# A change to a kernel

A Trainium2 kernel in raw Bass. Each change is traced through the code before it is run; then its result is given, and at the end why.

## The inputs

From the reference program:

~~~python
kernel_name = 'mk_macaron_d1_jaxref_r8_382a0a'
~~~

The reference program's inputs, by name, type and shape:

~~~text
L0_attn_x: float32 [1, 1024, 256]
L0_attn_Wq: float32 [256, 256]
L0_attn_Wk: float32 [256, 64]
L0_attn_Wv: float32 [256, 64]
L0_attn_Wo: float32 [256, 256]
L0_attn_bo: float32 [256]
L0_ffn_router_weight: float32 [8, 256]
L0_ffn_e_score_correction_bias: float32 [8]
L0_ffn_gate_w: float32 [8, 176, 256]
L0_ffn_up_w: float32 [8, 176, 256]
L0_ffn_down_w: float32 [8, 256, 176]
L0_ffn_shared_gate_w: float32 [352, 256]
L0_ffn_shared_up_w: float32 [352, 256]
L0_ffn_shared_down_w: float32 [256, 352]
~~~

## The kernel

This version passes the check below. Parts that the changes do not touch are left out, as marked.

~~~python
from contextlib import ExitStack
import concourse.bass as bass
from concourse import mybir
F32 = mybir.dt.float32
F32R = mybir.dt.float32r
BF16 = mybir.dt.bfloat16
I32 = mybir.dt.int32
ALU = mybir.AluOpType
ACT = mybir.ActivationFunctionType
AX_X = mybir.AxisListType.X
P = 128
T = 1024
TT = T // P
H = 256
HC = H // P
E = 8
NG = 4
I_MOE = 176
I_SHARED = 352
SH_BLOCKS = -(-I_SHARED // P)
RT_BLOCKS = E * I_MOE // P
BLOCKS = SH_BLOCKS + RT_BLOCKS
HALF = 512
STEPS = 2 * BLOCKS
LAST = BLOCKS - 2
GU = 4 * P
WB = GU + H
SCALE = 2.5
EPS = 1e-5
HEADS = 16
KV = 4
QG = HEADS // KV
D = 16
UNITS = TT * KV
QK_SCALE = 0.25
NEG = -1e30
GR = 2 * D
C_WQ = 0
C_WK = C_WQ + HC * QG * P
C_WV = C_WK + HC * P
C_WO = C_WV + HC * KV * D
C_RW = C_WO + QG * H
C_END = C_RW + HC * E
def macaron_kernel(nc, x_in, w_blocks, w_small, row_kind, router_bias, out_bias, out):
    with ExitStack() as ctx:
        def sb(name, shape, dt=F32, stack=ctx):
            return stack.enter_context(nc.sbuf_tensor(name, shape, dt))
        def sem(name):
            return ctx.enter_context(nc.semaphore(name))
        psum = ctx.enter_context(nc.psum_tensor("psum", [P, 8, 512], F32))
        bank = [psum[:, i, :] for i in range(8)]
        x = sb("x", [P, TT, H])
        xh = sb("xh", [P, HC, T], F32R)
# ... lines 54 to 61 left out
        zeros = sb("zeros", [P, 512], BF16)
# ... lines 63 to 66 left out
        kinds = sb("kinds", [P, 2])
        rbias = sb("rbias", [P, E])
        obias = sb("obias", [P, H])
        bst = sb("bst", [P, TT, 6])
        mv = sb("mv", [P, TT, 2])
        ve = sb("ve", [P, TT])
        lnv = sb("lnv", [P, TT])
        rs = sb("rs", [P, TT])
        nt = sb("nt", [P, 2, TT])
# ... lines 76 to 87 left out
            qs = sb("qs", [P, QG, T], F32R, attn_stack)
            qh = sb("qh", [P, 2, HALF], F32R, attn_stack)
            qb = sb("qb", [P, 2, HALF], F32, attn_stack)
# ... lines 91 to 95 left out
            vf = sb("vf", [P, TT + 1, KV, D], F32, attn_stack)
            vd = sb("vd", [P, TT, KV, D], F32, attn_stack)
            vc = sb("vc", [P, TT + 1, KV, GR], F32R, attn_stack)
            vdc = sb("vdc", [P, TT, KV, GR], F32R, attn_stack)
# ... lines 100 to 114 left out
        cw_dram = nc.dram_tensor("cw_dram", (TT * E, P), F32, kind="Internal").ap()
        s_x = [sem(f"s_x{k}") for k in range(2)]
        s_w = [sem(f"s_w{k}") for k in range(3)]
        s_small = sem("s_small")
        s_router = sem("s_router")
        s_rh = sem("s_rh")
        s_rl = sem("s_rl")
        s_const = sem("s_const")
        s_pool = sem("s_pool")
        s_ah = sem("s_ah")
        s_al = sem("s_al")
        s_dve = sem("s_dve")
        s_ve = sem("s_ve")
        s_ln = sem("s_ln")
        s_rs = sem("s_rs")
        s_xn = sem("s_xn")
        s_xt = sem("s_xt")
        s_xh = sem("s_xh")
        s_xl = sem("s_xl")
        s_lp = sem("s_lp")
# ... lines 135 to 153 left out
        s_down = sem("s_down")
        s_fin = sem("s_fin")
        s_xb = sem("s_xb")
        s_kp = sem("s_kp")
        s_kh = sem("s_kh")
        s_kl = sem("s_kl")
        s_vp = sem("s_vp")
        s_v = sem("s_v")
        s_qp = sem("s_qp")
        s_qh = sem("s_qh")
        s_qb = sem("s_qb")
        s_qs = sem("s_qs")
        s_pads = sem("s_pads")
        s_ring = [sem(f"s_ring{k}") for k in range(2)]
        s_qk = sem("s_qk")
        s_sel = sem("s_sel")
        s_nm = sem("s_nm")
        s_exp = sem("s_exp")
# ... lines 172 to 175 left out
        s_vz = sem("s_vz")
        s_vd = sem("s_vd")
        s_vch = sem("s_vch")
        s_vcl = sem("s_vcl")
        s_vr = [sem(f"s_vr{k}") for k in range(2)]
# ... lines 181 to 191 left out
        PAIRS = TT // 2
        block = ctx.enter_context(nc.Block())
        def small_part(k):
            return slice(k * C_RW // 3, (k + 1) * C_RW // 3)
# ... lines 196 to 199 left out
        def diagonal(v, k):
            return v[:, k, :].rearrange("p (g n) -> p g n", g=KV)[:, :, 0:GR]
# ... lines 202 to 209 left out
        def stage_of(b):
            return (b > 0) + (b > 4)
        N_CWB = [sum(len(expert_runs(b)) for b in range(RT_BLOCKS) if stage_of(b) == k) for k in range(3)]
        @block.sync
        def _(sp):
            x_tiles = x_in.rearrange("a (t p) h -> p (a t) h", p=P)
            sp.dma_start(x[:, 0:4, :], x_tiles[:, 0:4, :]).then_inc(s_x[0], 16)
            sp.dma_start(wraw[:, 0, :], w_blocks[:, 0, :]).then_inc(s_w[0], 16)
            sp.dma_start(x[:, 4:8, :], x_tiles[:, 4:8, :]).then_inc(s_x[1], 16)
            sp.dma_start(wraw[:, 1, :], w_blocks[:, 1, :]).then_inc(s_w[1], 16)
            sp.dma_start(wsm[:, C_RW:C_END], w_small[:, C_RW:C_END]).then_inc(s_router, 16)
            sp.dma_start(kinds[:], row_kind).then_inc(s_const, 16)
            sp.dma_start(rbias[:], router_bias.partition_broadcast(P)).then_inc(s_const, 16)
            sp.dma_start(obias[:], out_bias.partition_broadcast(P)).then_inc(s_const, 16)
            sp.dma_start(wsm[:, 0:C_RW], w_small[:, 0:C_RW]).then_inc(s_small, 16)
            for b in range(2, BLOCKS, 3):
                sp.dma_start(wraw[:, b:b + 3, :], w_blocks[:, b:b + 3, :]).then_inc(s_w[2], 16)
            def combine_weights(f):
                sp.wait_ge(s_cwc, f + 1)
                sp.dma_start(cw_dram, cwt[:]).then_inc(s_cwd, 16)
                sp.wait_ge(s_cwd, 16 * (f + 1))
                rows = cw_dram.rearrange("(e t) p -> e (t p)", e=E)
                for b in range(RT_BLOCKS):
                    if f == 0 and b == RT_BLOCKS - 3:
                        sp.wait_ge(s_al, 3)
                    for at, n, e in expert_runs(b):
                        sp.dma_start(cwb[at:at + n, b + 1, :], rows[e, :].partition_broadcast(n)).then_inc(s_cwb[stage_of(b)], 16)
            def to_places(i, k, first=False):
                if not first:
                    sp.wait_ge(s_qs, 2 * QG)
                    sp.wait_ge(s_kl, 2)
                    sp.wait_ge(s_qk, 4 * i - 4)
                alone = isinstance(i, int) and i == 0
                a = P if alone else 0
                w = slice(0, P) if alone else bass.ds(i * P - P, 2 * P)
                sp.dma_start(qring[:, k, :].rearrange("p (h q) -> p h q", h=QG).bitcast(F32), qs[:, :, bass.ds(i * P, P)].bitcast(F32)).then_inc(s_ring[k], 16)
                sp.dma_start(khring[:, k, a:2 * P].bitcast(F32), kh[:, w].bitcast(F32)).then_inc(s_ring[k], 16)
                sp.dma_start(klring[:, k, a:2 * P].bitcast(F32), kl[:, w].bitcast(F32)).then_inc(s_ring[k], 16)
                if not first:
                    sp.wait_ge(s_vcl, 4)
                    sp.wait_ge(s_av, 4 * i - 4)
                for dst, src in ((vprev, vc), (vdiff, vdc)):
                    v = src[:, bass.ds(i, 1), :, :].rearrange("p a g w -> p (a g) w")
                    sp.dma_start(diagonal(dst, k).bitcast(F32), v.bitcast(F32)).then_inc(s_vr[k], 16)
            combine_weights(0)
            sp.wait_ge(s_qs, QG)
            sp.wait_ge(s_kl, 1)
            sp.wait_ge(s_vcl, 2)
            to_places(0, 0, True)
            to_places(1, 1, True)
            with sp.Fori(1, TT // 2) as j:
                for k in range(2):
                    to_places(2 * j + k, k)
            combine_weights(1)
            out_tiles = out.rearrange("a (t p) h -> p (a t) h", p=P)
            for b in range(PAIRS):
                sp.wait_ge(s_fin, PAIRS + b + 1)
                sp.dma_start(out_tiles[:, 2 * b:2 * b + 2, :], x[:, 2 * b:2 * b + 2, :]).then_inc(s_out, 16)
            sp.wait_ge(s_out, 16 * PAIRS)
        @block.gpsimd
        def _(pool):
            pool.memset(ident[:], 0.0).then_inc(s_pool, 1)
            pool.memset(zeros[:], 0.0)
            pool.memset(negs[:, 0:P], 1.0 / 32)
            pool.memset(negs[:, P:2 * P], NEG)
            pool.memset(tie4[:], 1.0).then_inc(s_pool, 1)
            pool.memset(tie8[:], 1.0).then_inc(s_pool, 1)
            pool.wait_ge(s_pool, 3)
            pool.affine_select(out=ident[:], in_=ident[:], compare_op=ALU.not_equal, fill=1.0, base=0,
# ... lines 279 to 301 left out
            def low_parts(f):
                n = BLOCKS * f + 1
                low_gate_up(2, 0, n + 2)
                with pool.Fori(1, LAST // 2) as j:
                    for k in range(2):
                        low_gate_up(2 * j + k + 1, 1 - k, n + 2 * j + k + 1)
                        low_down(2 * j + k, k, n + 2 * j + k)
                low_gate_up(LAST + 1, 1, n + LAST + 1)
                low_down(LAST, 0, n + LAST)
                low_down(LAST + 1, 1, n + LAST + 1)
# ... lines 312 to 321 left out
            pool.memset(vf[:, 0, :, :], 0.0)
            pool.memset(vc[:, 0, :, :].bitcast(F32), 0.0).then_inc(s_vz, 1)
            pool.wait_ge(s_vz, 1)
            for h in range(2):
                a, z = h * TT // 2, (h + 1) * TT // 2
                pool.wait_ge(s_v, h + 1)
                pool.tensor_tensor(vd[:, a:z], vf[:, a + 1:z + 1, :, :], vf[:, a:z, :, :], ALU.subtract).then_inc(s_vd, 1)
                pool.wait_ge(s_vch, 2 * h + 1)
                pool.tensor_tensor(vc[:, a + 1:z + 1, :, D:GR], vf[:, a + 1:z + 1, :, :],
                                   vc[:, a + 1:z + 1, :, 0:D].bitcast(F32), ALU.subtract).then_inc(s_vcl, 1)
                pool.wait_ge(s_vch, 2 * h + 2)
                pool.tensor_tensor(vdc[:, a:z, :, D:GR], vd[:, a:z], vdc[:, a:z, :, 0:D].bitcast(F32),
                                   ALU.subtract).then_inc(s_vcl, 1)
# ... lines 335 to 346 left out
            def heads_low(i):
# ... lines 348 to 350 left out
                pool.tensor_tensor(ol[:], att[:], oh[:].bitcast(F32), ALU.subtract).then_inc(s_ol, 1)
                xs = x[:, i, :] if isinstance(i, int) else x[:, bass.ds(i, 1), :].rearrange("p a n -> p (a n)")
                pool.tensor_tensor(xs, xs, obias[:], ALU.add).then_inc(s_xb, 1)
            def unit_pair(j, first=False):
                for k in range(8):
# ... lines 356 to 359 left out
                    own_tile(j, k, first)
            unit_pair(0, True)
            with pool.Fori(1, TT // 2) as j:
                unit_pair(j)
            heads_low(TT - 1)
            low_parts(1)
        @block.scalar
        def _(act):
            def prep(p):
                if p:
                    act.preload_act_table_set("natural_log_exp_and_others")
                for h in range(2):
                    ts = slice(h * TT // 2, (h + 1) * TT // 2)
                    act.wait_ge(s_ve, 2 * p + h + 1)
                    act.activation(lnv[:, ts], ve[:, ts], ACT.Ln).then_inc(s_ln, 1)
                    act.wait_ge(s_ln, 4 * p + 2 * h + 1)
                    act.activation(rs[:, ts], lnv[:, ts], ACT.Exp, scale=-0.5).then_inc(s_ln, 1)
                    if p == 0 and h == 0:
                        first_blocks(0, 0)
                    for b in (2 * h, 2 * h + 1):
                        act.wait_ge(s_xt, PAIRS * p + b + 1)
                        act.activation(xh[:, :, 2 * P * b:2 * P * (b + 1)],
                                       bank[b].rearrange("p (c n) -> p c n", c=HC), ACT.Copy).then_inc(s_xh, 1)
            def high_gate_up(b, r, last):
                if last is not None:
                    act.wait_ge(s_u, last + 1)
                act.activation(wh[:, r, 0:GU], block_cols(b, 0, GU), ACT.Copy).then_inc(s_guh, 1)
            def high_down(b, r, last):
                if last is not None:
                    act.wait_ge(s_down, last + 1)
                act.activation(wh[:, r, GU:WB], block_cols(b, GU, WB), ACT.Copy).then_inc(s_dwh, 1)
            def half_step(f, j, k, first=False, last=False):
                s = STEPS * f + 4 * j + k
                act.wait_ge(s_g, s + 1)
                if not first:
                    act.wait_ge(s_hl, s - 3)
                act.activation(act_h[:, k, :], bank[4 + 2 * (k % 2)], ACT.Silu).then_inc(s_silu, 1)
                if first:
                    if k == 3:
                        high_gate_up(2, 0, s - 1)
                elif last:
                    if k == 0:
                        high_gate_up(LAST + 1, 1, s - 1)
                elif k % 2 == 0:
                    high_gate_up(2 * j + k // 2 + 1, (k // 2 + 1) % 2, s - 1)
                act.wait_ge(s_h, s + 1)
                if not first:
                    act.wait_ge(s_down, s - 3)
                act.activation(hh[:, k, :], act_h[:, k, :], ACT.Copy).then_inc(s_hh, 1)
                if last:
                    if k < 2:
                        high_down(LAST + k, k, s - 2)
                elif k % 2 == 0 and not first:
                    high_down(2 * j + k // 2, k // 2, s - 2)
            def first_blocks(f, b):
                if f == 0:
                    act.wait_ge(s_w[b], 16)
                high_gate_up(b, b, STEPS * f - 2 + b if f else None)
                high_down(b, b, STEPS * f - 2 + b if f else None)
            def ffn(f):
                def split_small(k):
                    if f == 0:
                        act.activation(ah[:, small_part(k)], wsm[:, small_part(k)], ACT.Copy).then_inc(s_ah, 1)
                half_step(f, 0, 0, first=True)
                if f == 0:
                    act.wait_ge(s_small, 16)
                split_small(0)
                half_step(f, 0, 1, first=True)
                split_small(1)
                act.wait_ge(s_logit, f + 1)
                act.activation(r8[:, 0, :], r8[:, 1, :], ACT.Exp, scale=-1.0).then_inc(s_er, 1)
                half_step(f, 0, 2, first=True)
                split_small(2)
                if f == 0:
                    act.wait_ge(s_w[2], 16 * 4)
                half_step(f, 0, 3, first=True)
                half_step(f, 1, 0)
                act.wait_ge(s_cwt, f + 1)
                act.activation(cwt[:], bank[7][0:TT * E, 0:P], ACT.Copy).then_inc(s_cwc, 1)
                for k in range(1, 4):
                    half_step(f, 1, k)
                with act.Fori(2, LAST // 2) as j:
                    for k in range(4):
                        half_step(f, j, k)
                for k in range(4):
                    half_step(f, LAST // 2, k, last=True)
            act.preload_act_table_set("natural_log_exp_and_others")
            prep(0)
            first_blocks(0, 1)
            act.wait_ge(s_router, 16)
            act.activation(rw[:, :, 0, :], wsm[:, C_RW:C_END].rearrange("p (c e) -> p c e", c=HC), ACT.Copy).then_inc(s_rh, 1)
            ffn(0)
            prep(1)
            for h in range(2):
                a, z = h * TT // 2, (h + 1) * TT // 2
                act.wait_ge(s_kp, h + 1)
                act.activation(kh[:, HALF * h:HALF * (h + 1)], bank[4], ACT.Copy).then_inc(s_kh, 1)
                act.wait_ge(s_v, h + 1)
                act.activation(vc[:, a + 1:z + 1, :, 0:D], vf[:, a + 1:z + 1, :, :], ACT.Copy).then_inc(s_vch, 1)
                act.wait_ge(s_vd, h + 1)
                act.activation(vdc[:, a:z, :, 0:D], vd[:, a:z], ACT.Copy).then_inc(s_vch, 1)
                for g in range(QG):
                    n = QG * h + g
                    act.wait_ge(s_qp, n + 1)
                    if n >= 2:
                        act.wait_ge(s_qs, n - 1)
                    b = bank[5 + g % 2]
                    act.activation(qh[:, n % 2, :], b, ACT.Copy, scale=QK_SCALE)
                    act.activation(qb[:, n % 2, :], b, ACT.Copy, scale=kinds[:, 0:1]).then_inc(s_qb, 1)
            for b in range(2):
                first_blocks(1, b)
            def unit(j, k, first=False):
                u = 8 * j + k
                s = k % 2
                if not (first and k == 0):
                    probs_high(u - 1, 1 - s, first and k < 3)
                if k in (1, 5) and not (first and k == 1):
                    inverse_sums(2 * j + (-1 if k == 1 else 0))
                act.wait_ge(s_nm, u + 1)
                if not (first and k < 2):
                    act.wait_ge(s_pt, u - 1)
                if k % 4 == 0 and not first:
                    act.wait_ge(s_rexp, 2 * j + k // 4 - 1)
                for h in range(QG):
                    lo = (h % 2) * 2 * P
                    i = act.activation(prob[:, s, h * P:(h + 1) * P], bank[2 * s + h // 2][:, lo:lo + P],
                                       ACT.Exp, bias=nmax[:, s, h:h + 1], accum_out=psums[:, k // 4, k % 4, h:h + 1])
                i.then_inc(s_exp, 1)
                if k in (2, 6) and not (first and k == 2):
                    heads_high(2 * j + (-1 if k == 2 else 0))
            def probs_high(u, s, first):
                act.wait_ge(s_pt, u + 1)
                if not first:
                    act.wait_ge(s_av, u - 1)
                act.activation(pall[:, s, 0, :], bank[4], ACT.Copy).then_inc(s_pah, 1)
            def inverse_sums(i):
                act.wait_ge(s_rt, i + 1)
                if not (isinstance(i, int) and i == 0):
                    act.wait_ge(s_att, i)
                act.activation(rden[:], bank[7], ACT.Copy).then_inc(s_rden, 1)
            def heads_high(i):
                act.wait_ge(s_att, i + 1)
                if not (isinstance(i, int) and i == 0):
                    act.wait_ge(s_wo, i)
                act.activation(oh[:], att[:], ACT.Copy).then_inc(s_oh, 1)
            for k in range(8):
                unit(0, k, True)
            with act.Fori(1, TT // 2) as j:
                for k in range(8):
                    unit(j, k)
            probs_high(UNITS - 1, 1, False)
            inverse_sums(TT - 1)
            heads_high(TT - 1)
            prep(2)
            ffn(1)
        @block.tensor
        def _(pe):
            def prep(p, h):
                if p == 0:
                    pe.wait_ge(s_pool, 6)
                for b in (2 * h, 2 * h + 1):
                    pe.wait_ge(s_xn, PAIRS * p + b + 1)
                    for c in range(HC):
                        for t in range(2):
                            at = (2 * c + t) * P
                            i = pe.transpose(bank[b][:, at:at + P], xn[:, 2 * b + t, c * P:(c + 1) * P], ident[:])
                    i.then_inc(s_xt, 1)
            def product(dst, left, right, n_left=None, first=True):
                pairs = [(0, 0), (0, 1), (1, 0)]
                chunks = len(left[0])
                for c in range(chunks):
                    for n, (a, b) in enumerate(pairs):
                        i = pe.matmul(dst, left[a][c], right[b][c], start=first and c == 0 and n == 0,
                                      stop=c == chunks - 1 and n == 2, skip_group_check=not first)
                return i
            def cols(w, at, n):
                return [w[:, at + c * n:at + (c + 1) * n] for c in range(HC)]
            def gate_up(f, j, k, t, r, first=False):
                s = STEPS * f + 4 * j + k
                if first:
                    pe.wait_ge(s_xl, PAIRS * 2 * f + 2 * t + 2)
                pe.wait_ge(s_gul, BLOCKS * f + 2 * j + r + 1)
                if not (first and k < 2):
# ... lines 543 to 547 left out
            def down(f, j, k, t, r):
                pe.wait_ge(s_dwl, BLOCKS * f + 2 * j + r + 1)
                pe.wait_ge(s_hl, STEPS * f + 4 * j + k + 1)
                for tt in range(4):
                    tile_ = 4 * t + tt
                    dst = bank[tile_ // 2][:, (tile_ % 2) * H:(tile_ % 2 + 1) * H]
                    left = [[v[:, k, tt * P:(tt + 1) * P]] for v in (hh, hl)]
                    right = [[w[:, r, GU:WB]] for w in (wh, wl)]
                    i = product(dst, left, right, first=False)
                i.then_inc(s_down, 1)
            def open_sums(banks):
                for b in banks:
                    pe.matmul(bank[b], zeros[:, 0:P], zeros[:], start=True, stop=False, skip_group_check=True)
# ... lines 561 to 567 left out
            def ffn(f):
                gate_up(f, 0, 0, 0, 0, True)
                prep(2 * f, 1)
                gate_up(f, 0, 1, 0, 1, True)
                if f == 0:
                    pe.wait_ge(s_rl, 1)
                pe.wait_ge(s_xl, PAIRS * (2 * f + 1))
                logits()
                open_sums((0, 1))
                down(f, 0, 0, 0, 0)
                gate_up(f, 0, 2, 1, 0, True)
                down(f, 0, 1, 0, 1)
                gate_up(f, 0, 3, 1, 1, True)
                pe.wait_ge(s_logit, f + 1)
                open_sums((2, 3))
                gate_up(f, 1, 0, 0, 0)
                down(f, 0, 2, 1, 0)
                pe.wait_ge(s_h, STEPS * f + 4)
                pe.wait_ge(s_cw, f + 1)
                pe.transpose(bank[7][0:TT * E, 0:P], r8[:, 6, :], ident[:]).then_inc(s_cwt, 1)
                pe.wait_ge(s_cwc, f + 1)
                gate_up(f, 1, 1, 1, 0)
                down(f, 0, 3, 1, 1)
                def rest_of_pair(j):
                    gate_up(f, j, 2, 0, 1)
                    down(f, j, 0, 0, 0)
                    gate_up(f, j, 3, 1, 1)
                    down(f, j, 1, 1, 0)
                with pe.Fori(1, LAST // 2 - 1) as j:
                    rest_of_pair(j)
                    gate_up(f, j + 1, 0, 0, 0)
                    down(f, j, 2, 0, 1)
                    gate_up(f, j + 1, 1, 1, 0)
                    down(f, j, 3, 1, 1)
                z = LAST // 2
                rest_of_pair(z - 1)
                gate_up(f, z, 0, 0, 0)
                down(f, z - 1, 2, 0, 1)
                gate_up(f, z, 1, 0, 1)
                down(f, z - 1, 3, 1, 1)
                gate_up(f, z, 2, 1, 0)
                down(f, z, 0, 0, 0)
                down(f, z, 1, 0, 1)
                gate_up(f, z, 3, 1, 1)
                down(f, z, 2, 1, 0)
                down(f, z, 3, 1, 1)
            parts = lambda at, n: [cols(w, at, n) for w in (ah, al)]
            xs = lambda a, z: [[v[:, c, a:z] for c in range(HC)] for v in (xh, xl)]
            prep(0, 0)
            ffn(0)
            prep(1, 0)
            prep(1, 1)
            for h in range(2):
                pe.wait_ge(s_xl, PAIRS + 2 * h + 2)
                if h:
                    pe.wait_ge(s_kl, h)
                product(bank[4], parts(C_WK, P), xs(HALF * h, HALF * (h + 1))).then_inc(s_kp, 1)
                if h:
                    pe.wait_ge(s_v, h)
                for t in range(TT // 2):
                    at = HALF * h + t * P
                    i = product(bank[7][:, t * KV * D:(t + 1) * KV * D], xs(at, at + P), parts(C_WV, KV * D))
                i.then_inc(s_vp, 1)
                for g in range(QG):
                    n = QG * h + g
                    if n >= 2:
                        pe.wait_ge(s_qb, n - 1)
                    left = [[w[:, C_WQ + (c * QG + g) * P:C_WQ + (c * QG + g + 1) * P] for c in range(HC)] for w in (ah, al)]
                    product(bank[5 + g % 2], left, xs(HALF * h, HALF * (h + 1))).then_inc(s_qp, 1)
            def scores(j, k, first):
                u, s, g, r = 8 * j + k, k % 2, k % 4, k // 4
                if g == 0:
                    pe.wait_ge(s_ring[r], 48 * (j + 1))
                if not (first and k < 2):
                    pe.wait_ge(s_exp, u - 1)
                rows = slice(32 * g, 32 * (g + 1))
                for h in range(QG):
                    q = qring[rows, r, h * P:(h + 1) * P]
                    lo = (h % 2) * 2 * P
                    b = bank[2 * s + h // 2]
                    if first and r == 0:
                        pe.matmul(b[:, lo:lo + P], negs[rows, 0:P], negs[rows, P:2 * P], start=True, stop=True)
                        a, z = P, 2 * P
                    else:
                        a, z = 0, 2 * P
                    pe.matmul(b[:, lo + a:lo + z], q, khring[rows, r, a:z], start=True, stop=False)
                    i = pe.matmul(b[:, lo + a:lo + z], q, klring[rows, r, a:z], start=False, stop=True)
                i.then_inc(s_qk, 1)
# ... lines 656 to 662 left out
            def values(j, g, s, r, first=False):
                i = 2 * j + r
                pe.wait_ge(s_pm, 4 * i + g + 1)
                if g == 0:
                    pe.wait_ge(s_vr[r], 32 * (j + 1))
                    if not first:
                        pe.wait_ge(s_att, i)
                cs = slice(g * P, (g + 1) * P)
                for w in range(2):
                    o = g == 0 and w == 0
                    pe.matmul(bank[6], vprev[:, r, cs], pall[:, s, w, :], start=o, stop=False, skip_group_check=True)
                for w in range(2):
                    m = pe.matmul(bank[6], vdiff[:, r, cs], pcur[:, s, w, :], start=False, stop=g == KV - 1 and w == 1, skip_group_check=True)
                m.then_inc(s_av, 1)
# ... lines 677 to 683 left out
            def project(i):
                pe.wait_ge(s_ol, i + 1)
                if not (isinstance(i, int) and i == 0):
                    pe.wait_ge(s_x2, i)
                left = [[v[:, h * P:(h + 1) * P] for h in range(QG)] for v in (oh, ol)]
                right = [[w[:, C_WO + h * H:C_WO + (h + 1) * H] for h in range(QG)] for w in (ah, al)]
                product(bank[5][:, 0:H], left, right).then_inc(s_wo, 1)
            def step(j, k, first=False):
                if k in (5, 1) and not (first and k == 1):
                    turn_sums(2 * j + (0 if k == 5 else -1))
                scores(j, k, first)
                if not (first and k == 0):
                    turn(8 * j + k - 1, (k + 1) % 2, first and k == 1)
                if not (first and k < 2):
                    values(j + (k - 2) // 8, (k - 2) % 4, k % 2, ((k - 2) // 4) % 2, first and k < 6)
                if k in (0, 4) and not (first):
                    project(2 * j + (-1 if k == 4 else -2))
            pe.wait_ge(s_qb, 2 * QG)
            for k in range(8):
                step(0, k, True)
            with pe.Fori(1, TT // 2) as j:
                for k in range(8):
                    step(j, k)
            turn(UNITS - 1, 1)
            values(TT // 2 - 1, 2, 0, 1)
            project(TT - 2)
            values(TT // 2 - 1, 3, 1, 1)
            turn_sums(TT - 1)
            project(TT - 1)
            prep(2, 0)
            ffn(1)
        @block.vector
        def _(dve):
            links = [0]
            def link(i):
                links[0] += 1
                i.then_inc(s_dve, 1)
                dve.wait_ge(s_dve, links[0])
            def stats(p, h):
                tiles = range(h * TT // 2, (h + 1) * TT // 2)
                ts = slice(tiles[0], tiles[-1] + 1)
                for t in tiles:
                    i = dve.bn_stats(bst[:, t, :], x[:, t, :])
                link(i)
                for t in tiles:
                    i = dve.bn_aggr(mv[:, t, :], bst[:, t, :])
                link(i)
                dve.tensor_scalar(ve[:, ts], mv[:, ts, 1], EPS, None, ALU.add).then_inc(s_ve, 1)
            def norm(p, h):
                tiles = range(h * TT // 2, (h + 1) * TT // 2)
                ts = slice(tiles[0], tiles[-1] + 1)
                dve.wait_ge(s_ln, 4 * p + 2 * h + 2)
                link(dve.tensor_tensor(nt[:, 0, ts], ve[:, ts], rs[:, ts], ALU.mult))
                link(dve.tensor_tensor(nt[:, 1, ts], nt[:, 0, ts], rs[:, ts], ALU.mult))
                link(dve.tensor_scalar(nt[:, 0, ts], nt[:, 1, ts], -0.5, 1.5, ALU.mult, ALU.add))
                link(dve.tensor_tensor(rs[:, ts], rs[:, ts], nt[:, 0, ts], ALU.mult))
                for b in (2 * h, 2 * h + 1):
                    for t in (2 * b, 2 * b + 1):
                        i = dve.tensor_scalar(xn[:, t, :], x[:, t, :], mv[:, t, 0:1], rs[:, t:t + 1],
                                              ALU.subtract, ALU.mult)
                    i.then_inc(s_xn, 1)
            def lows(p, h):
                for b in (2 * h, 2 * h + 1):
                    dve.wait_ge(s_xh, PAIRS * p + b + 1)
                    cs = slice(2 * P * b, 2 * P * (b + 1))
                    dve.tensor_tensor(xl[:, :, cs], bank[b].rearrange("p (c n) -> p c n", c=HC),
                                      xh[:, :, cs].bitcast(F32), ALU.subtract).then_inc(s_xl, 1)
            def route_scores(f):
                dve.wait_ge(s_lp, f + 1)
                lg = bank[3][:, 0:2 * TT * E].rearrange("p (t a e) -> p t a e", a=2, e=E)
                link(dve.tensor_copy(v3(r8[:, 0, :], E), lg[:, :, 0, :]))
                dve.tensor_tensor(v3(r8[:, 1, :], E), lg[:, :, 1, :], v3(r8[:, 0, :], E), ALU.add).then_inc(s_logit, 1)
            def rank(vals, n, tie, above, equal, dst):
                a = vals.unsqueeze(3).to_broadcast([P, TT, n, n])
# ... lines 758 to 767 left out
            def route_groups(f):
# ... lines 769 to 777 left out
                rank(v3(r4[:, 0, :], NG), NG, tie4, r16[:, 0, :], r16[:, 1, :], r4[:, 1, :])
                link(dve.tensor_scalar(r4[:, 2, :], r4[:, 1, :], 2.0, None, ALU.is_lt))
                gm = r4[:, 2, :].unsqueeze(2).to_broadcast([P, TT * NG, 2])
                link(dve.tensor_tensor(r8[:, 4, :].rearrange("p (g two) -> p g two", two=2), pairs, gm, ALU.mult))
            def route_experts(f):
                big = cwb[:, 3, :].rearrange("p (a n) -> p a n", a=2)
                rank(v3(r8[:, 4, :], E), E, tie8, big[:, 0, :], big[:, 1, :], r8[:, 5, :])
                link(dve.tensor_scalar(r8[:, 5, :], r8[:, 5, :], 2.0, None, ALU.is_lt))
                link(dve.tensor_tensor(r8[:, 5, :], r8[:, 5, :], r8[:, 2, :], ALU.mult))
                link(dve.tensor_reduce(r4[:, 3, 0:TT], v3(r8[:, 5, :], E), AX_X, ALU.add))
                link(dve.tensor_scalar(r4[:, 3, 0:TT], r4[:, 3, 0:TT], 1e-20, None, ALU.add))
                link(dve.reciprocal(r4[:, 3, TT:2 * TT], r4[:, 3, 0:TT]))
                link(dve.tensor_scalar(r4[:, 3, TT:2 * TT], r4[:, 3, TT:2 * TT], SCALE, None, ALU.mult))
                cw = r8[:, 6, :].rearrange("p (e t) -> p t e", e=E)
                dve.tensor_tensor(cw, v3(r8[:, 5, :], E), r4[:, 3, TT:2 * TT].unsqueeze(2).to_broadcast([P, TT, E]),
                                  ALU.mult).then_inc(s_cw, 1)
            def half_step(f, j, k, row=None):
                s = STEPS * f + 4 * j + k
                h = act_h[:, k, :]
                dve.wait_ge(s_silu, s + 1)
                if row is not None:
                    n = s + 1 - 4 * (f + 1)
                    dve.tensor_tensor(h, h, row, ALU.mult).then_inc(s_cwm, 1)
                    dve.wait_ge(s_cwm, n)
                dve.wait_ge(s_u, s + 1)
                dve.tensor_tensor(h, bank[5 + 2 * (k % 2)], h, ALU.mult).then_inc(s_h, 1)
                dve.wait_ge(s_hh, s + 1)
                dve.tensor_tensor(hl[:, k, :], h, hh[:, k, :].bitcast(F32), ALU.subtract).then_inc(s_hl, 1)
            def finish(f, h):
                dve.wait_ge(s_down, STEPS * (f + 1) - 2 + 2 * h)
                for b in (2 * h, 2 * h + 1):
                    xs = x[:, 2 * b:2 * b + 2, :].rearrange("p t h -> p (t h)")
                    i = dve.scalar_tensor_tensor(out=xs, in0=bank[b], scalar=0.5, in1=xs, op0=ALU.mult, op1=ALU.add)
                    i.then_inc(s_fin, 1)
            def ffn(f):
                def row_of(b, t):
                    if isinstance(b, int):
                        b = max(b - SH_BLOCKS + 1, 0)
                        return cwb[:, b, HALF * t:HALF * (t + 1)]
                    return cwb[:, bass.ds(b - SH_BLOCKS + 1, 1), HALF * t:HALF * (t + 1)].rearrange("p a n -> p (a n)")
                def pair(j):
                    for k in range(4):
                        half_step(f, j, k, row_of(2 * j + k // 2, k % 2))
                half_step(f, 0, 0)
                half_step(f, 0, 1)
                route_scores(f)
                route_groups(f)
                half_step(f, 0, 2)
                route_experts(f)
                half_step(f, 0, 3)
                dve.wait_ge(s_ones, f + 1)
                half_step(f, 1, 0, row_of(2, 0))
                half_step(f, 1, 1, row_of(2, 1))
                dve.wait_ge(s_cwb[0], 16 * N_CWB[0] * (f + 1))
                half_step(f, 1, 2, row_of(3, 0))
                half_step(f, 1, 3, row_of(3, 1))
                dve.wait_ge(s_cwb[1], 16 * N_CWB[1] * (f + 1))
                with dve.Fori(2, 4) as j:
                    pair(j)
                dve.wait_ge(s_cwb[2], 16 * N_CWB[2] * (f + 1))
                with dve.Fori(4, LAST // 2) as j:
                    pair(j)
                z = LAST // 2
                half_step(f, z, 0, row_of(LAST, 0))
                half_step(f, z, 1, row_of(LAST + 1, 0))
                half_step(f, z, 2, row_of(LAST, 1))
                finish(f, 0)
                half_step(f, z, 3, row_of(LAST + 1, 1))
                if f == 0:
                    dve.wait_ge(s_fin, PAIRS * f + 2)
                    stats(1, 0)
                    norm(1, 0)
                finish(f, 1)
                dve.wait_ge(s_fin, PAIRS * (f + 1))
            dve.wait_ge(s_x[0], 16)
            stats(0, 0)
            norm(0, 0)
            dve.wait_ge(s_x[1], 16)
            stats(0, 1)
            lows(0, 0)
            norm(0, 1)
            lows(0, 1)
            ffn(0)
            stats(1, 1)
            lows(1, 0)
            norm(1, 1)
            lows(1, 1)
            for h in range(2):
                cs = slice(HALF * h, HALF * (h + 1))
                dve.wait_ge(s_kh, h + 1)
                dve.tensor_tensor(kl[:, cs], bank[4], kh[:, cs].bitcast(F32), ALU.subtract).then_inc(s_kl, 1)
                dve.wait_ge(s_vp, h + 1)
                dve.tensor_copy(vf[:, 1 + h * TT // 2:1 + (h + 1) * TT // 2, :, :],
                                bank[7][:, 0:TT // 2 * KV * D].rearrange("p (t g d) -> p t g d", t=TT // 2, g=KV)).then_inc(s_v, 1)
                for n in range(QG * h, QG * (h + 1)):
                    dve.wait_ge(s_qb, n + 1)
                    dve.scalar_tensor_tensor(out=qs[:, n % QG, cs],
                                             in0=qh[:, n % 2, :].bitcast(F32), scalar=kinds[:, 1:2], in1=qb[:, n % 2, :],
                                             op0=ALU.mult, op1=ALU.add).then_inc(s_qs, 1)
            def pick_max(j, k):
                u, s = 8 * j + k, k % 2
                dve.wait_ge(s_qk, u + 1)
                dve.memset(idle[:], 0.0)
                v = psum[:, 2 * s:2 * s + 2, :].rearrange("p b (h w k) -> p (b h) w k", h=2, w=2)
                dve.copy_predicated(v[:, :, 0, :], sel_q[:].bitcast(I32), v[:, :, 1, :]).then_inc(s_sel, 1)
                dve.wait_ge(s_sel, u + 1)
                dve.tensor_reduce(nmax[:, s, :], v[:, :, 0, :], AX_X, ALU.max, negate=True).then_inc(s_nm, 1)
            def probs_low(u, s):
                dve.wait_ge(s_pah, u + 1)
# ... lines 887 to 895 left out
            def normalise(i):
# ... lines 897 to 899 left out
                dve.wait_ge(s_rden, i + 1)
                dve.tensor_tensor(att[:], bank[6], rden[:], ALU.mult).then_inc(s_att, 1)
            def add_heads(i):
                dve.wait_ge(s_wo, i + 1)
                dve.wait_ge(s_xb, i + 1)
                xs = x[:, i, :] if isinstance(i, int) else x[:, bass.ds(i, 1), :].rearrange("p a n -> p (a n)")
                dve.tensor_tensor(xs, bank[5][:, 0:H], xs, ALU.add).then_inc(s_x2, 1)
            def step(j, k, first=False):
                pick_max(j, k)
                if not (first and k == 0):
                    probs_low(8 * j + k - 1, (k + 1) % 2)
                if k == 4:
                    invert_sums(2 * j, 0)
                if k == 0 and not first:
                    invert_sums(2 * j - 1, 1)
                if k == 5:
                    normalise(2 * j)
                if k == 1 and not first:
                    normalise(2 * j - 1)
                if k in (0, 4) and not first:
                    add_heads(2 * j + (-1 if k == 4 else -2))
            dve.wait_ge(s_pads, 2)
            for k in range(8):
                step(0, k, True)
            with dve.Fori(1, TT // 2) as j:
                for k in range(8):
                    step(j, k)
            probs_low(UNITS - 1, 1)
            invert_sums(TT - 1, 1)
            add_heads(TT - 2)
            normalise(TT - 1)
            add_heads(TT - 1)
            dve.wait_ge(s_x2, TT)
            dve.memset(cwb[:, 0, :], 1.0).then_inc(s_ones, 1)
            stats(2, 0)
            norm(2, 0)
            stats(2, 1)
            lows(2, 0)
            norm(2, 1)
            lows(2, 1)
            ffn(1)
def _lay_out(np, a):
    def hidden_rows(shared, routed):
        pad = np.zeros((SH_BLOCKS * P - I_SHARED, H), np.float32)
        rows = np.concatenate([shared, pad, routed.reshape(E * I_MOE, H)])
        return rows.reshape(BLOCKS, P, H)
    gate = hidden_rows(a["L0_ffn_shared_gate_w"], a["L0_ffn_gate_w"]).reshape(BLOCKS, P, HC, P)
    up = hidden_rows(a["L0_ffn_shared_up_w"], a["L0_ffn_up_w"]).reshape(BLOCKS, P, HC, P)
    down = hidden_rows(a["L0_ffn_shared_down_w"].T, a["L0_ffn_down_w"].transpose(0, 2, 1))
    to_cols = lambda w: w.transpose(3, 0, 2, 1).reshape(P, BLOCKS, HC * P)
    blocks = np.concatenate([to_cols(gate), to_cols(up), down.transpose(1, 0, 2)], axis=2)
    wq = a["L0_attn_Wq"].reshape(HC, P, KV, QG, 1, D)
    wq = np.concatenate([wq, wq], axis=4).transpose(1, 0, 3, 2, 4, 5).reshape(P, HC * QG * P)
    wk = a["L0_attn_Wk"].reshape(HC, P, KV, 1, D)
# ... lines 954 to 959 left out
    kinds = np.zeros((P // (2 * D), 2, D, 2), np.float32)
# ... lines 961 to 967 left out
def kernel(**inputs):
# ... lines 969 to 974 left out
    args = [nc.dram_tensor(k, v.shape, _mybir.dt.from_np(v.dtype), kind="ExternalInput").ap() for k, v in arrays.items()]
    out = nc.dram_tensor("out_dram", (1, T, H), F32, kind="ExternalOutput").ap()
# ... lines 977 to 979 left out
~~~

## The check

Each version is built for the chip and then run in the instruction-level simulator with its race detector on. The run must end, and the outputs must be finite and agree with the reference within bounds. A version can fail by a data race, a semaphore race, a deadlock, NaN or inf, wrong values, a read of memory that it has not written, or a refusal by the build. The simulator fills memory that was never written with NaN and refuses most reads of bytes that still belong to an earlier tile.

## Change 1, to the kernel above

~~~diff
--- before.py
+++ after.py
@@ -22,6 +22,7 @@
 BLOCKS = SH_BLOCKS + RT_BLOCKS
 HALF = 512
 STEPS = 2 * BLOCKS
+WARM = 18
 LAST = BLOCKS - 2
 GU = 4 * P
 WB = GU + H
@@ -121,6 +122,7 @@
         s_rl = sem("s_rl")
         s_const = sem("s_const")
         s_pool = sem("s_pool")
+        s_zeros = sem("s_zeros")
         s_ah = sem("s_ah")
         s_al = sem("s_al")
         s_dve = sem("s_dve")
@@ -162,6 +164,7 @@
         s_qp = sem("s_qp")
         s_qh = sem("s_qh")
         s_qb = sem("s_qb")
+        s_qd = sem("s_qd")
         s_qs = sem("s_qs")
         s_pads = sem("s_pads")
         s_ring = [sem(f"s_ring{k}") for k in range(2)]
@@ -269,7 +272,7 @@
         @block.gpsimd
         def _(pool):
             pool.memset(ident[:], 0.0).then_inc(s_pool, 1)
-            pool.memset(zeros[:], 0.0)
+            pool.memset(zeros[:], 0.0).then_inc(s_zeros, 1)
             pool.memset(negs[:, 0:P], 1.0 / 32)
             pool.memset(negs[:, P:2 * P], NEG)
             pool.memset(tie4[:], 1.0).then_inc(s_pool, 1)
@@ -365,21 +368,17 @@
             low_parts(1)
         @block.scalar
         def _(act):
-            def prep(p):
-                if p:
-                    act.preload_act_table_set("natural_log_exp_and_others")
-                for h in range(2):
-                    ts = slice(h * TT // 2, (h + 1) * TT // 2)
-                    act.wait_ge(s_ve, 2 * p + h + 1)
-                    act.activation(lnv[:, ts], ve[:, ts], ACT.Ln).then_inc(s_ln, 1)
-                    act.wait_ge(s_ln, 4 * p + 2 * h + 1)
-                    act.activation(rs[:, ts], lnv[:, ts], ACT.Exp, scale=-0.5).then_inc(s_ln, 1)
-                    if p == 0 and h == 0:
-                        first_blocks(0, 0)
-                    for b in (2 * h, 2 * h + 1):
-                        act.wait_ge(s_xt, PAIRS * p + b + 1)
-                        act.activation(xh[:, :, 2 * P * b:2 * P * (b + 1)],
-                                       bank[b].rearrange("p (c n) -> p c n", c=HC), ACT.Copy).then_inc(s_xh, 1)
+            def inv_std(p, h):
+                ts = slice(h * TT // 2, (h + 1) * TT // 2)
+                act.wait_ge(s_ve, 2 * p + h + 1)
+                act.activation(lnv[:, ts], ve[:, ts], ACT.Ln).then_inc(s_ln, 1)
+                act.wait_ge(s_ln, 4 * p + 2 * h + 1)
+                act.activation(rs[:, ts], lnv[:, ts], ACT.Exp, scale=-0.5).then_inc(s_ln, 1)
+            def highs(p, h):
+                for b in (2 * h, 2 * h + 1):
+                    act.wait_ge(s_xt, PAIRS * p + b + 1)
+                    act.activation(xh[:, :, 2 * P * b:2 * P * (b + 1)],
+                                   bank[b].rearrange("p (c n) -> p c n", c=HC), ACT.Copy).then_inc(s_xh, 1)
             def high_gate_up(b, r, last):
                 if last is not None:
                     act.wait_ge(s_u, last + 1)
@@ -402,6 +401,8 @@
                         high_gate_up(LAST + 1, 1, s - 1)
                 elif k % 2 == 0:
                     high_gate_up(2 * j + k // 2 + 1, (k // 2 + 1) % 2, s - 1)
+                if last and k == 3 and f == 0:
+                    act.preload_act_table_set("natural_log_exp_and_others")
                 act.wait_ge(s_h, s + 1)
                 if not first:
                     act.wait_ge(s_down, s - 3)
@@ -444,28 +445,35 @@
                 for k in range(4):
                     half_step(f, LAST // 2, k, last=True)
             act.preload_act_table_set("natural_log_exp_and_others")
-            prep(0)
-            first_blocks(0, 1)
+            for h in range(2):
+                inv_std(0, h)
+                first_blocks(0, h)
+                highs(0, h)
             act.wait_ge(s_router, 16)
             act.activation(rw[:, :, 0, :], wsm[:, C_RW:C_END].rearrange("p (c e) -> p c e", c=HC), ACT.Copy).then_inc(s_rh, 1)
             ffn(0)
-            prep(1)
+            inv_std(1, 0)
             for h in range(2):
                 a, z = h * TT // 2, (h + 1) * TT // 2
+                highs(1, h)
+                if h == 0:
+                    inv_std(1, 1)
                 act.wait_ge(s_kp, h + 1)
                 act.activation(kh[:, HALF * h:HALF * (h + 1)], bank[4], ACT.Copy).then_inc(s_kh, 1)
-                act.wait_ge(s_v, h + 1)
-                act.activation(vc[:, a + 1:z + 1, :, 0:D], vf[:, a + 1:z + 1, :, :], ACT.Copy).then_inc(s_vch, 1)
-                act.wait_ge(s_vd, h + 1)
-                act.activation(vdc[:, a:z, :, 0:D], vd[:, a:z], ACT.Copy).then_inc(s_vch, 1)
                 for g in range(QG):
                     n = QG * h + g
                     act.wait_ge(s_qp, n + 1)
                     if n >= 2:
                         act.wait_ge(s_qs, n - 1)
-                    b = bank[5 + g % 2]
-                    act.activation(qh[:, n % 2, :], b, ACT.Copy, scale=QK_SCALE)
-                    act.activation(qb[:, n % 2, :], b, ACT.Copy, scale=kinds[:, 0:1]).then_inc(s_qb, 1)
+                    act.activation(qh[:, n % 2, :], bank[5 + g % 2], ACT.Copy, scale=QK_SCALE).then_inc(s_qh, 1)
+                    if g % 2 == 0:
+                        act.activation(qb[:, 0, :], bank[5], ACT.Copy, scale=kinds[:, 0:1]).then_inc(s_qb, 1)
+                    if g == 1:
+                        act.wait_ge(s_v, h + 1)
+                        act.activation(vc[:, a + 1:z + 1, :, 0:D], vf[:, a + 1:z + 1, :, :], ACT.Copy).then_inc(s_vch, 1)
+                    if g == 2:
+                        act.wait_ge(s_vd, h + 1)
+                        act.activation(vdc[:, a:z, :, 0:D], vd[:, a:z], ACT.Copy).then_inc(s_vch, 1)
             for b in range(2):
                 first_blocks(1, b)
             def unit(j, k, first=False):
@@ -510,7 +518,9 @@
             probs_high(UNITS - 1, 1, False)
             inverse_sums(TT - 1)
             heads_high(TT - 1)
-            prep(2)
+            for h in range(2):
+                inv_std(2, h)
+                highs(2, h)
             ffn(1)
         @block.tensor
         def _(pe):
@@ -613,11 +623,13 @@
                 down(f, z, 3, 1, 1)
             parts = lambda at, n: [cols(w, at, n) for w in (ah, al)]
             xs = lambda a, z: [[v[:, c, a:z] for c in range(HC)] for v in (xh, xl)]
+            pe.wait_ge(s_zeros, 1)
+            for n in range(WARM):
+                pe.matmul(bank[7], zeros[:, 0:P], zeros[:], start=True, stop=True)
             prep(0, 0)
             ffn(0)
-            prep(1, 0)
-            prep(1, 1)
             for h in range(2):
+                prep(1, h)
                 pe.wait_ge(s_xl, PAIRS + 2 * h + 2)
                 if h:
                     pe.wait_ge(s_kl, h)
@@ -631,7 +643,7 @@
                 for g in range(QG):
                     n = QG * h + g
                     if n >= 2:
-                        pe.wait_ge(s_qb, n - 1)
+                        pe.wait_ge(s_qs, n - 1)
                     left = [[w[:, C_WQ + (c * QG + g) * P:C_WQ + (c * QG + g + 1) * P] for c in range(HC)] for w in (ah, al)]
                     product(bank[5 + g % 2], left, xs(HALF * h, HALF * (h + 1))).then_inc(s_qp, 1)
             def scores(j, k, first):
@@ -719,12 +731,13 @@
                 links[0] += 1
                 i.then_inc(s_dve, 1)
                 dve.wait_ge(s_dve, links[0])
-            def stats(p, h):
+            def bn(h):
+                for t in range(h * TT // 2, (h + 1) * TT // 2):
+                    i = dve.bn_stats(bst[:, t, :], x[:, t, :])
+                link(i)
+            def variance(h):
                 tiles = range(h * TT // 2, (h + 1) * TT // 2)
                 ts = slice(tiles[0], tiles[-1] + 1)
-                for t in tiles:
-                    i = dve.bn_stats(bst[:, t, :], x[:, t, :])
-                link(i)
                 for t in tiles:
                     i = dve.bn_aggr(mv[:, t, :], bst[:, t, :])
                 link(i)
@@ -733,10 +746,11 @@
                 tiles = range(h * TT // 2, (h + 1) * TT // 2)
                 ts = slice(tiles[0], tiles[-1] + 1)
                 dve.wait_ge(s_ln, 4 * p + 2 * h + 2)
-                link(dve.tensor_tensor(nt[:, 0, ts], ve[:, ts], rs[:, ts], ALU.mult))
+                link(dve.scalar_tensor_tensor(out=nt[:, 0, ts], in0=ve[:, ts], scalar=-0.5, in1=rs[:, ts],
+                                              op0=ALU.mult, op1=ALU.mult))
                 link(dve.tensor_tensor(nt[:, 1, ts], nt[:, 0, ts], rs[:, ts], ALU.mult))
-                link(dve.tensor_scalar(nt[:, 0, ts], nt[:, 1, ts], -0.5, 1.5, ALU.mult, ALU.add))
-                link(dve.tensor_tensor(rs[:, ts], rs[:, ts], nt[:, 0, ts], ALU.mult))
+                link(dve.scalar_tensor_tensor(out=rs[:, ts], in0=nt[:, 1, ts], scalar=1.5, in1=rs[:, ts],
+                                              op0=ALU.add, op1=ALU.mult))
                 for b in (2 * h, 2 * h + 1):
                     for t in (2 * b, 2 * b + 1):
                         i = dve.tensor_scalar(xn[:, t, :], x[:, t, :], mv[:, t, 0:1], rs[:, t:t + 1],
@@ -791,7 +805,7 @@
                 cw = r8[:, 6, :].rearrange("p (e t) -> p t e", e=E)
                 dve.tensor_tensor(cw, v3(r8[:, 5, :], E), r4[:, 3, TT:2 * TT].unsqueeze(2).to_broadcast([P, TT, E]),
                                   ALU.mult).then_inc(s_cw, 1)
-            def half_step(f, j, k, row=None):
+            def half_step(f, j, k, row=None, meanwhile=None):
                 s = STEPS * f + 4 * j + k
                 h = act_h[:, k, :]
                 dve.wait_ge(s_silu, s + 1)
@@ -801,6 +815,8 @@
                     dve.wait_ge(s_cwm, n)
                 dve.wait_ge(s_u, s + 1)
                 dve.tensor_tensor(h, bank[5 + 2 * (k % 2)], h, ALU.mult).then_inc(s_h, 1)
+                if meanwhile:
+                    meanwhile()
                 dve.wait_ge(s_hh, s + 1)
                 dve.tensor_tensor(hl[:, k, :], h, hh[:, k, :].bitcast(F32), ALU.subtract).then_inc(s_hl, 1)
             def finish(f, h):
@@ -842,38 +858,56 @@
                 half_step(f, z, 1, row_of(LAST + 1, 0))
                 half_step(f, z, 2, row_of(LAST, 1))
                 finish(f, 0)
-                half_step(f, z, 3, row_of(LAST + 1, 1))
                 if f == 0:
-                    dve.wait_ge(s_fin, PAIRS * f + 2)
-                    stats(1, 0)
+                    dve.wait_ge(s_fin, 2)
+                    bn(0)
+                half_step(f, z, 3, row_of(LAST + 1, 1), (lambda: variance(0)) if f == 0 else None)
+                if f == 0:
                     norm(1, 0)
                 finish(f, 1)
-                dve.wait_ge(s_fin, PAIRS * (f + 1))
             dve.wait_ge(s_x[0], 16)
-            stats(0, 0)
+            bn(0)
+            variance(0)
             norm(0, 0)
             dve.wait_ge(s_x[1], 16)
-            stats(0, 1)
+            bn(1)
+            variance(1)
             lows(0, 0)
             norm(0, 1)
             lows(0, 1)
             ffn(0)
-            stats(1, 1)
-            lows(1, 0)
-            norm(1, 1)
-            lows(1, 1)
-            for h in range(2):
+            def keys_low(h):
                 cs = slice(HALF * h, HALF * (h + 1))
                 dve.wait_ge(s_kh, h + 1)
                 dve.tensor_tensor(kl[:, cs], bank[4], kh[:, cs].bitcast(F32), ALU.subtract).then_inc(s_kl, 1)
+            def take_values(h):
                 dve.wait_ge(s_vp, h + 1)
                 dve.tensor_copy(vf[:, 1 + h * TT // 2:1 + (h + 1) * TT // 2, :, :],
                                 bank[7][:, 0:TT // 2 * KV * D].rearrange("p (t g d) -> p t g d", t=TT // 2, g=KV)).then_inc(s_v, 1)
-                for n in range(QG * h, QG * (h + 1)):
-                    dve.wait_ge(s_qb, n + 1)
-                    dve.scalar_tensor_tensor(out=qs[:, n % QG, cs],
+            def both_parts(h):
+                for g in range(QG):
+                    n = QG * h + g
+                    dve.wait_ge(s_qh, n + 1)
+                    if g % 2:
+                        dve.tensor_scalar(qb[:, 1, :], bank[6], kinds[:, 0:1], None, ALU.mult).then_inc(s_qd, 1)
+                        dve.wait_ge(s_qd, n // 2 + 1)
+                    else:
+                        dve.wait_ge(s_qb, n // 2 + 1)
+                    dve.scalar_tensor_tensor(out=qs[:, g, HALF * h:HALF * (h + 1)],
                                              in0=qh[:, n % 2, :].bitcast(F32), scalar=kinds[:, 1:2], in1=qb[:, n % 2, :],
                                              op0=ALU.mult, op1=ALU.add).then_inc(s_qs, 1)
+            lows(1, 0)
+            dve.wait_ge(s_fin, PAIRS)
+            bn(1)
+            variance(1)
+            keys_low(0)
+            norm(1, 1)
+            take_values(0)
+            both_parts(0)
+            lows(1, 1)
+            keys_low(1)
+            take_values(1)
+            both_parts(1)
             def pick_max(j, k):
                 u, s = 8 * j + k, k % 2
                 dve.wait_ge(s_qk, u + 1)
@@ -931,9 +965,11 @@
             add_heads(TT - 1)
             dve.wait_ge(s_x2, TT)
             dve.memset(cwb[:, 0, :], 1.0).then_inc(s_ones, 1)
-            stats(2, 0)
+            bn(0)
+            variance(0)
             norm(2, 0)
-            stats(2, 1)
+            bn(1)
+            variance(1)
             lows(2, 0)
             norm(2, 1)
             lows(2, 1)
~~~

### Trace

1. The diff in order.
 - `WARM = 18`, and new semaphores `s_zeros` and `s_qd`. `s_qh` already exists.
 - Pool: `memset(zeros)` now increments `s_zeros`.
 - ScalarE: `prep` splits into `inv_std` and `highs`. One table preload moves into the last `half_step` of ffn(0). `first_blocks(0, 1)` runs before `highs(0, 1)`. In the attention projections `inv_std(1, 1)` and `highs` are interleaved, `vc`/`vdc` copies move to g == 1 and g == 2, `qh` increments `s_qh`, and `qb` is written only for even g, with `s_qb`.
 - TensorE: 18 matmuls into bank 7; `prep(1, h)` moves into the h loop; the wait before reusing bank 5 or 6 becomes `s_qs`.
 - VectorE: `stats` splits into `bn` and `variance`; `norm` is fused from four operations to three; `half_step` gains `meanwhile`; odd g of `qb` is computed here from bank 6 under `s_qd`; the order between ffn(0) and attention changes; the closing `s_fin` wait of `ffn` moves.

2. Warm-up. `pe.wait_ge(s_zeros, 1)` is met by the increment attached to `pool.memset(zeros[:], 0.0)`, so the operand bytes are written. Each matmul is 512 fp32 columns, one bank, bf16 operands. Does anything else use bank 7 at that time? Its next users are later products of the same engine, and the PSUM skill page says matmul writes land in issue order. Nobody reads the warm-up values. Closed.

3. First ScalarE phase. The order is `inv_std(0,0)`, `first_blocks(0,0)`, `highs(0,0)`, `inv_std(0,1)`, `first_blocks(0,1)`, `highs(0,1)`. `first_blocks(0,1)` waits for `s_w[1]` at 16, a DMA that depends on no compute, and its `last` is None. `inv_std(0,1)` waits for `s_ve` 2, and VectorE runs `variance(1)` before `lows(0, 0)`. No cycle among the printed lines.

4. The fused `norm`. Is the value kept? nt0 = -0.5·ve·rs, nt1 = nt0·rs, and rs becomes (nt1 + 1.5)·rs. That equals the old rs·(1.5 − 0.5·ve·rs²). Each step is linked through `s_dve`, whose Python count follows trace order with no hardware loop around it. In `ffn`, `meanwhile` runs only in the unrolled last step, at f == 0, so its link count is also static. Values agree.

5. The end of ffn(0). VectorE does `finish(0,0)`, waits for `s_fin` 2, does `bn(0)`, then step z,3 with `variance(0)` after `s_h`. `variance` waits only on its own links, so ScalarE's wait for `s_h` is not held up. `s_ve` becomes 3. ScalarE copies `hh`, then `inv_std(1, 0)` waits for `s_ve` 3 and raises `s_ln` to 6, which `norm(1, 0)` wants. The `hh` copy needs `s_down` of an earlier step, which TensorE issues without `norm`. Silu of step z,3 precedes the preload; afterwards only Copy, Ln and Exp run before ffn(1)'s Silu, and the ScalarE skill page says copy appears in every set. The f == 0 test keeps the preload out of ffn(1).

6. The moved `s_fin` wait. `lows(1, 0)` reads banks 0 and 1 and touches no `x`. `dve.wait_ge(s_fin, PAIRS)` stands before `bn(1)`, which reads tiles 4 to 7 of `x`. Before TensorE's `prep(1,1)` overwrites banks 2 and 3, `s_xn` 7 must come from `norm(1,1)`, after that wait. Ordered.

7. Projections, h = 0.
 - TensorE: `prep(1,0)` on `s_xn` 5, 6; then `s_xl` 6.
 - ScalarE: `highs(1,0)`, then `inv_std(1,1)` on `s_ve` 4.
 - VectorE: `lows(1,0)` raises `s_xl` to 6, then `bn(1)`, `variance(1)` raise `s_ve` to 4, then `keys_low(0)` on `s_kh` 1.
 - ScalarE reaches `kh` after `s_kp` 1, which needs only `s_xl` 6. `norm(1,1)` wants `s_ln` 8, given before `kh`. `take_values(0)` gives `s_v` 1, which ScalarE's g == 1 wants. No cycle.

8. The two halves of `qb`. For n = 0: ScalarE writes `qh[:, 0]` (`s_qh` 1) and `qb[:, 0]` (`s_qb` 1); VectorE waits for both. For n = 1: ScalarE writes `qh[:, 1]` (`s_qh` 2), then VectorE reads bank 6 after that wait, so the two engines do not meet on bank 6; `s_qd` 1 orders the result. For n = 2, TensorE waits for `s_qs` 1, which follows both ScalarE reads of bank 5; for n = 3 it waits for `s_qs` 2, after VectorE's read of bank 6. For n = 7: `s_qd` 4, `s_qs` 8. `tensor_scalar` takes one PSUM tensor and a `[P, 1]` scalar, a legal form. Ordered.

9. h = 1. TensorE's `prep(1,1)` needs `s_xn` 7 and 8, raised by `norm(1,1)` before `both_parts(0)`. `highs(1,1)` follows ScalarE's h = 0 loop; `lows(1,1)` follows `both_parts(0)`; `s_xl` reaches 8. The K product waits for `s_kl` 1, the V product for `s_v` 1. Every wait here is reachable. Pool's waits on `s_vch` 2h + 1 and 2h + 2 keep their order, since the g == 1 copy precedes the g == 2 copy.

10. Does every reader of `s_qb` follow the new count? The only increment is under `if g % 2 == 0:`, at g = 0 and 2 for h = 0 and 1, so the final value is 4. VectorE asks for `n // 2 + 1`, at most 4. TensorE's reuse wait was changed to `s_qs`. One further reader is printed in the tensor block, after `step`, and no hunk covers it:
 `pe.wait_ge(s_qb, 2 * QG)`
 QG = HEADS // KV = 4, so it asks for 8. Before the change ScalarE incremented once for each of the eight n, giving 8. Now the value stops at 4.

11. Could something else raise `s_qb`? The projection loop is straight Python and runs once; no later printed line increments it. The left-out parts are unaltered, and the old per-n waits, `s_qb` at n + 1, counted exactly ScalarE's eight increments. An additional hidden source would have broken those waits in the passing version.

12. Consequence. TensorE stands before `step(0, 0, True)`, so `scores` never raises `s_qk`. VectorE waits in `pick_max` for `s_qk` 1, ScalarE in `unit` for `s_nm` 1, and the run cannot end. SP sticks as well: inside its Fori, `s_qk` at 4·2 − 4 = 4 is never met.

13. Remaining places. The last phase, `bn(0)`, `variance(0)`, `norm(2, 0)` with `inv_std(2, h)` and `highs(2, h)`, keeps the old order. `gate_up` and the `first_low_parts` helper are partly left out and unchanged.

14. Weighing. The reordered work before attention is ordered by printed waits, and no earlier race was found. The unmet wait is certain on every schedule: 4 increments against a demand of 8. The forecast is a hang at TensorE's entry to the attention units.

Verdict before the run: it deadlocks (chance of passing: 2 in 100).

### Result

The version deadlocked.

~~~text
DeadlockException: Deadlock detected!
simulate(): machine quiescent with 33 timeline(s) still parked — deadlock:
  core 0 I-1867: parked on SemWait { wait: SyncWait { sync_type: semaphore, id: 154, ant_name: Some("s_qb"), wait_mode: sem_ge_imm, wait_value: Some(8), wait_reg: None }, receive_overhead_ns: 12 }
  core 0 I-323: parked on SemWait { wait: SyncWait { sync_type: semaphore, id: 166, ant_name: Some("s_pal"), wait_mode: sem_ge_imm, wait_value: Some(1), wait_reg: None }, receive_overhead_ns: 35 }
  core 0 I-3350: parked on SemWait { wait: SyncWait { sync_type: semaphore, id: 160, ant_name: Some("s_qk"), wait_mode: sem_ge_imm, wait_value: Some(1), wait_reg: None }, receive_overhead_ns: 7 }
[cut]
~~~

## Trying a fix

Step 10 found it: parked I-1867 wants `s_qb` 8, against four increments. I-3350's `s_qk` 1 follows from it; the message is cut. To stay a full gate on banks 5 and 6 it needs a count covering both engines' reads of them; `s_qs` 8 does, whereas `s_qb` 4 leaves out the reads of bank 6 for n = 7.

~~~diff
--- before.py
+++ after.py
@@ -711,5 +711,5 @@
                 if k in (0, 4) and not (first):
                     project(2 * j + (-1 if k == 4 else -2))
-            pe.wait_ge(s_qb, 2 * QG)
+            pe.wait_ge(s_qs, 2 * QG)
             for k in range(8):
                 step(0, k, True)
~~~

`both_parts` raises `s_qs` once for each of eight n, the eighth time after the last reads of banks 5 and 6 and after `lows(1, 1)` and `keys_low(1)`. All eight products are issued before the gate, so it adds no cycle. The count of 8 is final. A second fault in the attention loop or a left-out line could have been hidden, but the printed waits there are unchanged. Chance of passing: 92 in 100.

The patched version passed the check.

The run confirms that `s_qs` 8 is reached, and the check found no second fault; the patched version was not run on a chip. The patch cures the fault and keeps the change. It gives up a possible overlap: step 0's `scores` writes only banks 0 and 1, yet waits for the last `qs` part. The gate could likely stand after step 0, though the lines of `turn` are left out.

## Why change 1 failed

The deciding rule is counting in the code: a wait above the total of its increments never passes. Before the change ScalarE read banks 5 and 6 alone and signalled once for every n, so its own count was a full gate. The hang guide of the Trainium skill lists unsatisfiable semaphore waits as a cause of hangs, so a chip would hang too (not run).

The trace in hindsight. The forecast was right, and by the real cause: step 10 decided it. Step 12's consequence agrees with the message; its claim that SP stops at `s_qk` 4 is correct by the code, though the part of the message shown does not confirm it.

Recounted: `s_xl` 6, `s_ve` 4, `s_ln` 8, `s_xn` 7 and `s_qd` 4 all hold. Step 13 names a `first_low_parts` helper that no printed line shows. Steps 1 and 13 miss two removals: the table preload of `prep(2)` is dropped, not moved, and so is the closing `s_fin` wait of `ffn(1)`. Neither is needed: by the printed lines only Copy, Ln and Exp run on ScalarE between the new preload and `prep(2)`'s old place, and SP waits on `s_fin` itself before it stores the output.

Step 11 rested partly on left-out lines, and its last sentence is too strong: a hidden increment after the eighth would not have broken the old waits. The result shows that none lifted `s_qb` to 8. The pass of the patched version supports the orders of steps 2 to 9 in the simulator. The trace named no second fault, and none showed.

To carry over. When a change makes a semaphore's increment conditional or moves part of its work to another engine, recount the total and compare it with every wait on that semaphore, including waits in unchanged lines of other engines.
